# Gated multi-head cross-attention over layer-normalised, masked context with split-precision projections

A Trainium2 kernel in raw Bass, and a series of changes to it. Each change is traced through the code, then its result is given.

The kernel walks 64 slot pairs, each slot being one batch element and one group of four heads. In a typical pair the tensor engine projects keys and values, forms weighted sums for an earlier pair and writes new scores into PSUM banks 0 to 5. The scalar engine evacuates PSUM and applies scale, mask bias and exponential, while the vector engine finds row maxima, subtracts them from `prob` and divides by the denominators. The Pool engine finishes the row statistics and computes chunk sums and the residual additions of all batches but the last. Counting semaphores such as `s_mm`, `s_out`, `sub_done`, `exp_done`, `pv_mm`, `pv_out` and `k_done` order the engines over the rotating buffers `prob`, `kT`, `qT` and `v_sb` and over the banks.

## The inputs

The reference program's inputs, by name, type and shape:

~~~text
x: float32 [32, 112, 512]
ctx_2048: float32 [32, 375, 512]
mask_BxS2_bf1: bool [32, 375]
L0_xattn_Wq: float32 [512, 512]
L0_xattn_Wk: float32 [512, 512]
L0_xattn_Wv: float32 [512, 512]
L0_xattn_Wo: float32 [512, 512]
L0_xattn_ln_gamma: float32 [512]
L0_xattn_ln_beta: float32 [512]
L0_xattn_gate: float32 [1]
~~~

## The kernel

This version passes the check below. Parts that the changes do not touch are left out, as marked.

~~~python
from contextlib import ExitStack
import concourse.bass as bass
from concourse import mybir
F32 = mybir.dt.float32
F32R = mybir.dt.float32r
U8 = mybir.dt.uint8
ALU = mybir.AluOpType
ACT = mybir.ActivationFunctionType
AX = mybir.AxisListType
B, T, S, D = 32, 112, 375, 512
HEADS, HD = 16, 32
KT = D // 128
HC = 128 // HD
ST, SP_ = 3, 125
SE = S + 1
GB = 4
GROUPS = B // GB
GN = GB * T
SLOTS = B * KT
PAIRS = SLOTS // 2
HT = HC * T
BLK = HT // 32
NB = 6
VB = 3
XB = 4
QB = 3
SCALE = float(HD) ** -0.5
EPS = 1e-5
LOWEST = -3e38
WARM_UP = 7
PASSES = ((0, 0), (0, 1), (1, 0))
def xattn(nc, xT, x, ctx, ctxT, mask, wqT, wkT, wvT, woT, gamma, beta, gate, out, row_max):
    es = ExitStack()
    with es:
        def sb(name, shape, dt=F32):
            return es.enter_context(nc.sbuf_tensor(name, shape, dt))
        def sem(name):
            return es.enter_context(nc.semaphore(name))
        w_kvo = [sb(f"w_{w}", [128, 2, KT, D], F32R) for w in "kvo"]
        wk, wv, wo = w_kvo
        WN = KT * D
        QN = KT * T
        STAGED = 2 * GB * QN
        shared_q = sb("shared_q", [128, STAGED + QB * QN + 4 * WN])
        staged = shared_q[:, 0:STAGED].rearrange("p (g b c t) -> p g b c t", g=2, b=GB, c=KT)
        qT = shared_q[:, STAGED:STAGED + QB * QN].rearrange("p (b c t) -> p b c t", b=QB, c=KT)
        raw0 = STAGED + QB * QN
        raw_k, raw_v, raw_o, raw_q = [
            shared_q[:, raw0 + i * WN:raw0 + (i + 1) * WN].rearrange("p (c n) -> p c n", c=KT)
            for i in (1, 2, 3, 0)]
        prob = shared_q[:, raw0:raw0 + NB * ST * HT].rearrange("p (q j n) -> p q j n", q=NB, j=ST)
        q_kept = nc.dram_tensor("q_kept", (GROUPS, 128, GB * QN), F32, kind="Internal").ap()
        XR = 4 * KT * GN
        shared_r = sb("shared_r", [128, XR], F32R)
        behind_r = nc.sbuf_base
        def cut_r(at, *shape):
            n = 1
            for k in shape:
                n *= k
            names = "abcd"[:len(shape)]
            ap = shared_r[:, at:at + n].rearrange(
                f"p ({' '.join(names)}) -> p {' '.join(names)}", **dict(zip(names, shape)))
            return at + n, ap
        at, xr = cut_r(0, 2, 2, KT, GN)
        at, cT = cut_r(0, 2, 2, KT, SE)
        at, oT = cut_r(at, 2, KT, T)
        rest = behind_r - 4 * (XR - at)
        x4 = [nc.alloc_sbuf_tensor_at("x4", [128, HC * ST * BLK], F32, offset=rest),
              sb("x4_odd", [128, HC * ST * BLK])]
        rmax = nc.alloc_sbuf_tensor_at("rmax", [128, 2, ST * BLK], F32,
                                       offset=rest + 4 * HC * ST * BLK)
        sizes = {"v": VB * ST * D, "pv": 8 * T, "den": 4 * T, "kT": 2 * SE, "sum": 2 * HT,
                 "free": 560}
        place, at = {}, 0
        for name, n in sizes.items():
            place[name] = at
            at += n
        shared_f = sb("shared_f", [128, at])
        f_at = nc.sbuf_base - 4 * at
        wq = nc.alloc_sbuf_tensor_at("wq", [128, 2, KT, D], F32R, offset=f_at)
        XRAW = 2 * WN
        def cut_f(name):
            return shared_f[:, place[name]:place[name] + sizes[name]]
        xraw = shared_f[:, XRAW:XRAW + 2 * KT * GN].rearrange("p (g c n) -> p g c n", g=2, c=KT)
        MASK = XRAW + 2 * KT * GN
# ... lines 86 to 91 left out
        psum = cut_f("sum").rearrange("p (q n) -> p q n", q=2)
        rows = sb("rows", [128, ST, D])
        cn = sb("cn", [128, 2 * KT, S])
        xy = sb("xy", [128, XB, D])
        gated = sb("gated", [128, D])
        gbo = sb("gbo", [128, D])
        mean_w = sb("mean_w", [128, 128])
        bv = sb("bv", [128, KT])
        ident = sb("ident", [128, 128])
        ones = sb("ones", [128, HD])
        maskT = sb("maskT", [128, ST, B])
        gam = sb("gam", [128, KT])
        bet = sb("bet", [128, KT])
        gat = sb("gat", [128, 1])
        stats = sb("stats", [128, ST, 6])
        mv = sb("mv", [128, 2, ST, 2])
        half = sb("half", [128, ST])
        vare = sb("vare", [128, ST])
        rs0 = sb("rs0", [128, ST])
        tmp = sb("tmp", [128, ST])
        rstd = sb("rstd", [128, 2, ST])
        top = sb("top", [128, BLK])
        dsum = sb("dsum", [128, BLK])
        rden = sb("rden", [128, BLK])
        rspread = sb("rspread", [128, HT])
        psum_all = es.enter_context(nc.psum_tensor("banks", [128, 8, 512], F32))
        bank = [psum_all[:, i, :] for i in range(8)]
        KB, VO = 6, 7
        spread = bank[0][:, 0:HT]
        last_bank = {2: (bank[3], bank[4]), 3: (bank[5], bank[1])}
        sum_k, sum_v, sum_b, part = gated, xy[:, 0, :], xy[:, 1, :], gbo
        mean_bank = {"k": bank[3], "v": bank[5]}
        bv_bank, bo_bank = bank[4][:, 0:KT], bank[5]
        ld_const = sem("ld_const")
        ld_w = {w: sem(f"ld_w{w}") for w in "kvo"}
        ld_wq = [sem(f"ld_wq{k}") for k in range(KT)]
        ld_x0 = [sem(f"ld_x0{k}") for k in range(KT)]
        ld_xT = [sem(f"ld_xT{i}") for i in range(2)]
        ld_rows = sem("ld_rows")
        ld_ctx = [sem(f"ld_ctx{i}") for i in range(2 * KT)]
        ld_x = [sem(f"ld_x{i}") for i in range(XB)]
        kept = [sem(f"kept{i}") for i in range(2)]
        ld_q = [sem(f"ld_q{i}") for i in range(QB)]
        ld_mask = sem("ld_mask")
        stored = [sem(f"stored{i}") for i in range(XB)]
        ident_done = sem("ident_done")
        ident_step = sem("ident_step")
        pad_done = sem("pad_done")
        wq_hi = sem("wq_hi")
        wq_done = sem("wq_done")
        x0_hi = sem("x0_hi")
# ... lines 143 to 184 left out
        spread_done = sem("spread_done")
        sub_done = sem("sub_done")
        exp_done = sem("exp_done")
        sum_half = sem("sum_half")
        sum_done = sem("sum_done")
        pv_mm = sem("pv_mm")
        pv_out = sem("pv_out")
        dsum_done = sem("dsum_done")
        rden_done = sem("rden_done")
        rspread_done = sem("rspread_done")
        o_norm = sem("o_norm")
        o_hi = sem("o_hi")
        o_done = sem("o_done")
# ... lines 198 to 210 left out
        wT = {"k": wkT, "v": wvT, "o": woT}
        def need(engine, s, value):
            if value > 0:
                engine.wait_ge(s, value)
        def q_bank(g, m):
            return bank[KT + (m + 2) % KT] if g else bank[m]
        def score_place(n, j):
            r = 3 * (n % 2) + j
            if r < 2:
                return (0, 1, 2, 3), (r, r, r, r)
            if r < 4:
                return (0, 1, 4, 5), (r, r, r - 2, r - 2)
            return (2, 3, 4, 5), (r - 2, r - 2, r - 2, r - 2)
        def score_view(n, j):
            banks, places = score_place(n, j)
            at = [512 * b + T * q for b, q in zip(banks, places)]
            whole = psum_all[0:SP_, 0, 0:T]
            return bass.AP(tensor=whole.tensor, offset=at[0],
                           ap=[whole.ap[0], [at[2] - at[0], 2], [512, 2], [1, T]])
        def whole(b):
            return 0 <= b < B - 1
        def pair(m):
            return 0 <= m < PAIRS
        def last_chunk(k):
            return pv[:, ((B - 1) % 2 * KT + k) * T:((B - 1) % 2 * KT + k + 1) * T]
        def load_ctx(queue, m):
            need(queue, c_done, m - 2 * KT + 1)
            queue.dma_start(cn[:, m % (2 * KT), :], ctxT_v[m // KT, :, m % KT, :]) \
                .then_inc(ld_ctx[m % (2 * KT)], 16)
        def load_rows(queue, c):
            need(queue, stats_done, c)
            for part in (slice(0, 120), slice(120, SP_)):
                queue.dma_start(rows[part, :, :], rows_v[c, part, :, :]).then_inc(ld_rows, 16)
        @block.sync
        def _(sync):
            def load_xT(n):
                g = n % 2
                sync.dma_start(xraw[:, g, :, :], xT_v[:, :, n * GN:n * GN + GN]) \
                    .then_inc(ld_xT[g], 16)
            def load_w(w, dst):
                sync.dma_start(dst, wT[w].rearrange("(c p) n -> p c n", p=128)).then_inc(ld_w[w], 16)
            def load_x(c):
                need(sync, stored[c % XB], c // XB * 16)
                sync.dma_start(xy[0:T, c % XB, :], x[c, :, :]).then_inc(ld_x[c % XB], 16)
            def store(c):
                sync.wait_ge(y_done, c + 1)
                sync.dma_start(out[c, :, :], xy[0:T, c % XB, :]).then_inc(stored[c % XB], 16)
            def keep_q(n):
                sync.wait_ge(q_out, n * KT + KT)
                sync.dma_start(q_kept[n, :, :], staged[:, n % 2, :, :, :]
                               .rearrange("p b c t -> p (b c t)")).then_inc(kept[n % 2], 16)
            def load_q(c):
                if c < GB:
                    sync.wait_ge(kept[0], 16)
                if c >= QB:
                    sync.wait_ge(s_mm, 2 * (c - QB) + 2)
                sync.dma_start(qT[:, c % QB, :, :].rearrange("p c t -> p (c t)"),
                               q_kept[c // GB, :, c % GB * QN:c % GB * QN + QN]) \
                    .then_inc(ld_q[c % QB], 16)
# ... lines 270 to 343 left out
        def _(pool):
# ... lines 345 to 352 left out
            def mask_bias():
                pool.wait_ge(mask_out, 1)
                pool.tensor_scalar(maskT[0:SP_, :, :], maskT[0:SP_, :, :], -1.0, 3e38,
                                   ALU.add, ALU.mult).then_inc(mask_step, 1)
                pool.wait_ge(mask_step, 1)
                pool.tensor_scalar(maskT[0:SP_, :, :], maskT[0:SP_, :, :], 3e38, None, ALU.mult) \
                    .then_inc(mask_step, 1)
                pool.wait_ge(mask_step, 2)
            STEPS = 5
            steps = [0]
            def then(ins):
                ins.then_inc(ln_step, 1)
                steps[0] = steps[0] + 1
                pool.wait_ge(ln_step, steps[0])
            def row_statistics(c):
                P = SP_
# ... lines 369 to 380 left out
            def products(dst, raw, factor, s_step, s_ready):
                for k in range(KT):
# ... lines 383 to 387 left out
                    if k > 0:
                        pool.wait_ge(s_step, 2 * k)
                        pool.tensor_tensor(dst[:, :], dst[:, :], part[:, :], ALU.add) \
                            .then_inc(s_step if k < KT - 1 else s_ready, 1)
            def context_lo(m):
                p, k = m // KT % 2, m % KT
                pool.wait_ge(c_hi, m + 1 - KT)
                pool.tensor_tensor(cT[:, p, 1, k, 0:S], cn[:, m % (2 * KT), :],
                                   cT[:, p, 0, k, 0:S].bitcast(F32), ALU.subtract) \
                    .then_inc(c_done, 1)
            def add_bias(c):
                pool.wait_ge(ld_x[c % XB], (c // XB + 1) * 16)
                pool.tensor_tensor(xy[0:T, c % XB, :], xy[0:T, c % XB, :], gbo[0:T, :], ALU.add) \
                    .then_inc(xb_done, 1)
            def result(c):
                pool.wait_ge(xb_done, c + 1)
                pool.wait_ge(y_out, c + 1)
                pool.tensor_tensor(xy[0:T, c % XB, :], xy[0:T, c % XB, :], gated[0:T, :], ALU.add) \
                    .then_inc(y_done, 1)
# ... lines 407 to 416 left out
            def slot_pair(m):
                c, odd = divmod(m, 2)
                if m == 0:
                    mask_bias()
                if pair(m - 2):
                    sum_chunks(2 * m - 4)
                    sum_chunks(2 * m - 3)
                if not odd and m >= 0:
                    if c + 1 < B and c > 0:
                        row_statistics(c + 1)
                    if c > 2:
                        add_bias(c - 3)
                if odd and c > 2:
                    result(c - 3)
                for n in (2 * m + 6, 2 * m + 7):
                    if n < SLOTS:
                        context_lo(n)
# ... lines 434 to 466 left out
        def _(act):
            def load_x0(k):
                act.dma_start(xraw[:, 0, k, :], xT_v[:, k, 0:GN]).then_inc(ld_x0[k], 16)
# ... lines 470 to 479 left out
            def q_group(n):
                if n > 1:
                    act.wait_ge(kept[n % 2], n // 2 * 16)
                for m in range(KT):
                    act.wait_ge(q_mm, n * KT + m + 1)
                    act.activation(staged[:, n % 2, :, m, :], q_bank(n % 2, m)[:, 0:GN]
                                   .rearrange("p (b t) -> p b t", t=T), ACT.Copy).then_inc(q_out, 1)
# ... lines 487 to 494 left out
            def weight_hi(w, raw, dst):
                for k in range(KT):
                    if w == "o":
                        act.wait_ge(ld_w[w], 16)
                    else:
                        act.wait_ge(centred[w], k + 1)
                    act.activation(dst[:, 0, k, :], raw[:, k, :], ACT.Copy).then_inc(w_hi[w], 1)
# ... lines 502 to 521 left out
            def scores_out(n):
                c, u = divmod(n, KT)
                act.wait_ge(s_mm, n // 2 + 1)
                if u == 0:
                    act.wait_ge(rstd_done, c + 1)
                if n == 0:
                    act.wait_ge(mask_step, 2)
                if n < NB:
                    act.wait_ge(low_done, n + 1)
                for j in range(ST):
                    act.activation(prob[0:SP_, n % NB, j, :]
                                   .rearrange("p (a h t) -> p a h t", a=2, h=2),
                                   score_view(n, j), ACT.Identity,
                                   bias=maskT[0:SP_, j, c:c + 1],
                                   scale=rstd[0:SP_, c % 2, j:j + 1]).then_inc(s_out, 1)
            def exponential(n):
                for j in range(ST):
                    act.wait_ge(sub_done, n * ST + j + 1)
                    act.activation(prob[0:SP_, n % NB, j, :], prob[0:SP_, n % NB, j, :],
                                   ACT.Exp, scale=SCALE).then_inc(exp_done, 1)
            def k_out(n):
                act.wait_ge(k_mm, n + 1)
                act.activation(kT[:, n % 2, :], bank[KB][:, 0:SE], ACT.Copy).then_inc(k_done, 1)
            def v_out(c, j, b=VO):
                act.wait_ge(v_mm, c * ST + j + 1)
                if j == 0:
                    act.wait_ge(rstd_done, c + 1)
                act.activation(v_sb[0:SP_, c % VB, j, :], bank[b][0:SP_, :], ACT.Copy,
                               scale=rstd[0:SP_, c % 2, j:j + 1]).then_inc(v_done, 1)
            def high_half(b):
                act.wait_ge(o_norm, b + 1)
                need(act, y_mm, b)
                act.activation(oT[:, 0, :, :].rearrange("p c t -> p (c t)"),
                               pv[:, b % 2 * HT:b % 2 * HT + HT], ACT.Copy).then_inc(o_hi, 1)
            def gated_out(b, at=VO):
                act.wait_ge(y_mm, b + 1)
                need(act, y_done, b)
                act.activation(gated[0:T, :], bank[at][0:T, :], ACT.Copy, scale=gat[0:T, 0:1]) \
                    .then_inc(y_out, 1)
            def last_high(k):
                act.wait_ge(last_norm, k + 1)
                act.activation(oT[:, 0, k, :], last_chunk(k), ACT.Copy).then_inc(last_hi, 1)
            def weighted_out(p, b=KB):
                act.wait_ge(pv_mm, p + 2)
                if p % KT == 0 and p > 0:
                    act.wait_ge(dsum_done, p // KT)
                if p % KT == 0 and p > KT:
                    act.wait_ge(o_done, p // KT - 1)
                to_pv = place["pv"] + p % 8 * T
                step = place["den"] + p % 4 * T - to_pv
                dst = shared_f[:, to_pv:to_pv + 2 * step] \
                    .rearrange("p (a n) -> p a n", a=2)[:, :, 0:2 * T]
                act.activation(dst, bank[b][:, 0:4 * T].rearrange("p (a n) -> p a n", a=2),
                               ACT.Copy).then_inc(pv_out, 2)
            def first_out(m):
                c, odd = divmod(m, 2)
                if not odd:
                    v_out(c, 0)
                elif c < B - 1:
                    v_out(c, 2)
                else:
                    gated_out(c - 3)
            def second_out(m):
                c, odd = divmod(m, 2)
                if not odd:
                    v_out(c, 1)
                if odd and 3 <= c < B - 1:
                    gated_out(c - 3)
            def slot_pair(m):
                c, odd = divmod(m, 2)
                if pair(m):
                    second_out(m)
                if odd and c > 1:
                    high_half(c - 2)
                if pair(m - 3):
                    weighted_out(2 * m - 6)
                if pair(m - 2):
                    exponential(2 * m - 3)
                if m == PAIRS - 1:
                    exponential(SLOTS - 4)
                if pair(m):
                    scores_out(2 * m)
                if pair(m + 1):
                    k_out(2 * m + 2)
                if m == PAIRS - 1:
                    exponential(SLOTS - 3)
                if pair(m):
                    scores_out(2 * m + 1)
                if pair(m + 1):
                    first_out(m + 1)
                if m == -1:
                    act.wait_ge(mask_mm, 1)
                    act.activation(maskT[0:SP_, :, :],
                                   bank[3][0:SP_, 0:ST * B].rearrange("p (j b) -> p j b", j=ST),
                                   ACT.Copy).then_inc(mask_out, 1)
                for n in (2 * m + 6, 2 * m + 7):
                    if n < SLOTS:
                        context_hi(n)
                if pair(m + 1):
                    k_out(2 * m + 3)
                if pair(m - 1) and m < PAIRS - 1:
                    exponential(2 * m - 2)
            for m in range(-1, PAIRS):
                slot_pair(m)
            v_out(B - 1, 2)
            weighted_out(SLOTS - 6, 1)
            gated_out(B - 3, KB)
            high_half(B - 2)
            weighted_out(SLOTS - 4, 2)
            exponential(SLOTS - 2)
            gated_out(B - 2)
            exponential(SLOTS - 1)
            for k in range(KT):
                last_high(k)
        @block.vector
        def _(dve):
            def split(src, hi, lo, s_hi, count, s_done):
                dve.tensor_copy(hi, src).then_inc(s_hi, 1)
                dve.wait_ge(s_hi, count)
                dve.tensor_tensor(lo, src, hi.bitcast(F32), ALU.subtract).then_inc(s_done, 1)
            for k in range(KT):
                dve.wait_ge(ld_x0[k], 16)
                dve.tensor_copy(xr[:, 0, 0, k, :], xraw[:, 0, k, :]).then_inc(x0_hi, 1)
                dve.wait_ge(wq_hi, k + 1)
                dve.tensor_tensor(wq[:, 1, k, :], raw_q[:, k, :], wq[:, 0, k, :].bitcast(F32),
                                  ALU.subtract).then_inc(wq_done, 1)
                dve.wait_ge(x0_hi, k + 1)
                dve.tensor_tensor(xr[:, 0, 1, k, :], xraw[:, 0, k, :],
                                  xr[:, 0, 0, k, :].bitcast(F32), ALU.subtract) \
                    .then_inc(x0_done if k < KT - 1 else xr_done, 1)
            def x_group(n):
                i, g = divmod(n, 2)
                dve.wait_ge(ld_xT[g], (i + g) * 16)
                if n > 1:
                    dve.wait_ge(q_mm, (n - 1) * KT)
                split(xraw[:, g, :, :], xr[:, g, 0, :, :], xr[:, g, 1, :, :], xr_hi, n, xr_done)
            def statistics(c):
                dve.wait_ge(ld_rows, (c + 1) * 32)
                need(dve, rstd_done, c - 1)
                need(dve, stats_done, c)
                for j in range(ST):
                    dve.bn_stats(stats[0:SP_, j, :], rows[0:SP_, j, :]).then_inc(bn_step, 1)
                dve.wait_ge(bn_step, (c + 1) * ST)
                for j in range(ST):
                    last = dve.bn_aggr(mv[0:SP_, c % 2, j, :], stats[0:SP_, j, :])
                last.then_inc(stats_done, 1)
            def weight_lo(w, raw, dst):
                for k in range(KT):
                    dve.wait_ge(w_hi[w], k + 1)
                    dve.tensor_tensor(dst[:, 1, k, :], raw[:, k, :], dst[:, 0, k, :].bitcast(F32),
                                      ALU.subtract).then_inc(w_done[w], 1)
            def scaled_sum(w, raw, dst):
                dve.wait_ge(ld_w[w], 16)
                dve.tensor_scalar(dst[:, :], raw[:, 0, :], gam[:, 0:1], None, ALU.mult) \
                    .then_inc(sum_ready[w], 1)
                for k in range(1, KT):
                    dve.wait_ge(sum_ready[w], k)
                    dve.scalar_tensor_tensor(dst[:, :], raw[:, k, :], gam[:, k:k + 1], dst[:, :],
                                             ALU.mult, ALU.add).then_inc(sum_ready[w], 1)
            def centre(w, raw):
                dve.wait_ge(mean_mm[w], 1)
                if w == "v":
                    dve.wait_ge(b_ready, 1)
                for k in range(KT):
                    dve.scalar_tensor_tensor(raw[:, k, :], raw[:, k, :], gam[:, k:k + 1],
                                             mean_bank[w], ALU.mult, ALU.subtract) \
                        .then_inc(centred[w], 1)
            x_group(1)
            statistics(0)
            dve.wait_ge(ld_const, 48)
            scaled_sum("k", raw_k, sum_k)
            x_group(2)
            scaled_sum("v", raw_v, sum_v)
            centre("k", raw_k)
            x_group(3)
            weight_lo("k", raw_k, wk)
            centre("v", raw_v)
            x_group(4)
            weight_lo("v", raw_v, wv)
            x_group(5)
            weight_lo("o", raw_o, wo)
            statistics(1)
            x_group(6)
            x_group(7)
            dve.wait_ge(q_mm, (GROUPS - 1) * KT)
            for k in range(KT):
                dve.wait_ge(ld_ctx[k], 16)
                dve.tensor_copy(cT[:, 0, 0, k, 0:S], cn[:, k, :]).then_inc(c0_hi, 1)
                dve.wait_ge(c0_hi, k + 1)
                dve.tensor_tensor(cT[:, 0, 1, k, 0:S], cn[:, k, :],
                                  cT[:, 0, 0, k, 0:S].bitcast(F32), ALU.subtract).then_inc(c_done, 1)
            def maxima_of(p):
                return rspread[:, :] if p // 2 == PAIRS - 2 else spread
            def row_maximum(p):
                dve.wait_ge(ld_max[p % 2], (p // 2 + 1) * 16)
                dve.tensor_reduce(top[:, :], x4[p % 2][:, :].rearrange("p (a k) -> p k a", k=BLK),
                                  AX.X, ALU.max).then_inc(top_done, 1)
                dve.wait_ge(top_done, p + 1)
                dve.transpose(maxima_of(p).rearrange("p (k a) -> p k a", a=32),
                              top[:, :].unsqueeze(2).to_broadcast([128, BLK, 32])) \
                    .then_inc(spread_done, 1)
            def quadrant_maxima(n):
                need(dve, max_stored, 16 * (n - 1))
                for j in range(ST):
                    dve.wait_ge(s_out, n * ST + j + 1)
                    last = dve.tensor_reduce(
                        rmax[:, n % 2, BLK * j:BLK * j + BLK],
                        prob[:, n % NB, j, :].rearrange("p (k a) -> p k a", a=32),
                        AX.X, ALU.max, apply_transpose=True)
                last.then_inc(quad_max, 1)
            def subtract_maximum(p):
                dve.wait_ge(spread_done, p + 1)
                for j in range(ST):
                    dve.tensor_tensor(prob[0:SP_, p % NB, j, :], prob[0:SP_, p % NB, j, :],
                                      maxima_of(p)[0:SP_, :], ALU.subtract).then_inc(sub_done, 1)
            def normalise(b):
                dve.wait_ge(pv_out, b * KT + KT)
                dve.tensor_reduce(dsum[:, :], den.rearrange("p (k a) -> p k a", a=32), AX.X, ALU.max,
                                  apply_transpose=True).then_inc(dsum_done, 1)
                dve.wait_ge(dsum_done, b + 1)
                dve.reciprocal(rden[:, :], dsum[:, :]).then_inc(rden_done, 1)
                dve.wait_ge(rden_done, b + 1)
                dve.transpose(rspread[:, :].rearrange("p (k a) -> p k a", a=32),
                              rden[:, :].unsqueeze(2).to_broadcast([128, BLK, 32])) \
                    .then_inc(rspread_done, 1)
                dve.wait_ge(rspread_done, b + 1)
                o = pv[:, b % 2 * HT:b % 2 * HT + HT]
                dve.tensor_tensor(o, o, rspread[:, :], ALU.mult).then_inc(o_norm, 1)
            def low_half(b):
                dve.wait_ge(o_hi, b + 1)
                dve.tensor_tensor(oT[:, 1, :, :].rearrange("p c t -> p (c t)"),
                                  pv[:, b % 2 * HT:b % 2 * HT + HT],
                                  oT[:, 0, :, :].rearrange("p c t -> p (c t)").bitcast(F32),
                                  ALU.subtract).then_inc(o_done, 1)
            def last_divide(k):
                d = den[:, k * T:k * T + T]
                if k < 2:
                    dve.wait_ge(pv_out, SLOTS - 2)
                    dve.reciprocal(d, d).then_inc(last_step, 1)
                    o = last_chunk(k)
                else:
                    dve.wait_ge(pv_mm, SLOTS - KT + k + 1)
                    dve.reciprocal(d, last_bank[k][1][:, 0:T]).then_inc(last_step, 1)
                    o = last_bank[k][0][:, 0:T]
                dve.wait_ge(last_step, k + 1)
                dve.tensor_tensor(last_chunk(k), o, d, ALU.mult).then_inc(last_norm, 1)
            def last_low(k):
                dve.wait_ge(last_hi, k + 1)
                dve.tensor_tensor(oT[:, 1, k, :], last_chunk(k), oT[:, 0, k, :].bitcast(F32),
                                  ALU.subtract).then_inc(last_done, 1)
            def last_result():
                dve.wait_ge(xb_done, B)
                dve.wait_ge(y_mm, B)
                dve.wait_ge(y_done, B - 1)
                y = xy[0:T, (B - 1) % XB, :]
                dve.scalar_tensor_tensor(y, bank[KB][0:T, :], gat[0:T, 0:1], y, ALU.mult, ALU.add) \
                    .then_inc(y_done, 1)
            def without_maximum(p):
                row_maximum(p)
                subtract_maximum(p)
            def slot_pair(m):
                c, odd = divmod(m, 2)
                if odd and c > 1:
                    low_half(c - 2)
                if odd and c + 2 < B and c + 2 > 2:
                    statistics(c + 2)
                if m == 0:
                    statistics(2)
                if not odd and c > 1:
                    normalise(c - 2)
                if m == PAIRS - 1:
                    without_maximum(SLOTS - 4)
                    without_maximum(SLOTS - 3)
                quadrant_maxima(2 * m)
                quadrant_maxima(2 * m + 1)
                if pair(m - 1) and m < PAIRS - 1:
                    without_maximum(2 * m - 2)
                    without_maximum(2 * m - 1)
            for m in range(PAIRS):
                slot_pair(m)
            normalise(B - 2)
            low_half(B - 2)
            without_maximum(SLOTS - 2)
            without_maximum(SLOTS - 1)
            last_divide(0)
            last_divide(1)
# ... lines 808 to 815 left out
        def _(pe):
            def product(dst, pairs, start=True, stop=True):
                for k, (l, m) in enumerate(pairs):
                    last = pe.matmul(dst, l, m, start=(start and k == 0),
                                     stop=(stop and k == len(pairs) - 1))
                return last
            def q_group(n):
                pe.wait_ge(xr_done, n + 1)
# ... lines 824 to 838 left out
            def q_pass(g, k, m, a, c, e):
                return pe.matmul(q_bank(g, m)[:, 0:GN],
                                 wq[:, a, k, 128 * m:128 * m + 128], xr[:, g, c, k, :],
                                 start=(k == 0 and e == 0),
                                 stop=(k == KT - 1 and e == len(PASSES) - 1))
            def mean(w, total, behind_q):
                pe.wait_ge(sum_ready[w], KT)
                pe.wait_ge(q_out, behind_q)
                pe.matmul(mean_bank[w], mean_w[:, :], total[:, :], start=True, stop=True) \
                    .then_inc(mean_mm[w], 1)
            def beta_through_v():
                pe.wait_ge(b_ready, 1)
                for m in range(KT):
                    last = pe.matmul(bv_bank[:, m:m + 1], sum_b[:, 128 * m:128 * m + 128],
                                     ones[:, 0:1], start=True, stop=True)
                last.then_inc(bv_mm, 1)
            def beta_through_o():
                pe.wait_ge(bo_ready, 1)
                pe.wait_ge(q_out, 4 * KT)
                pe.matmul(bo_bank[0:T, :], mean_w[:, 0:T], gated[:, :], start=True, stop=True) \
                    .then_inc(bo_mm, 1)
            def first_q_group():
                for k in range(KT):
                    for e, (a, c) in enumerate(((0, 0), (1, 0), (0, 1))):
# ... lines 863 to 867 left out
                        elif k < KT - 1:
                            pe.wait_ge(x0_done, k + 1)
                        else:
                            pe.wait_ge(xr_done, 1)
                        for m in range(KT):
# ... lines 873 to 876 left out
            for _ in range(WARM_UP):
                pe.matmul(bank[7][:, 0:128], ident[:, :], ident[:, :], start=True, stop=True)
            first_q_group()
            q_group(1)
# ... lines 881 to 889 left out
            def project_k(n):
# ... lines 891 to 897 left out
                if n % 2:
                    pe.wait_ge(k_done, n)
                else:
                    need(pe, k_done, n)
                    need(pe, pv_out, n - 6)
                product(bank[KB][:, 0:SE],
                        [(wk[:, a, k, 128 * u:128 * u + 128], cT[:, c % 2, d, k, :])
                         for k in range(KT) for a, d in PASSES]).then_inc(k_mm, 1)
            def project_v(c, j, b=VO):
                if c == 0 and j == 0:
                    pe.wait_ge(q_out, GROUPS * KT)
                if j == 0 and c > 3:
                    pe.wait_ge(y_out, c - 3)
                elif b == VO:
                    need(pe, v_done, c * ST + j)
                product(bank[b][0:SP_, :],
                        [(cT[:, c % 2, d, k, SP_ * j:SP_ * j + SP_], wv[:, a, k, :])
                         for k in range(KT) for a, d in PASSES]).then_inc(v_mm, 1)
            def output(b, behind_v, at=VO):
                pe.wait_ge(o_done, b + 1)
                pe.wait_ge(v_done, behind_v)
                product(bank[at][0:T, :],
                        [(oT[:, a, k, :], wo[:, d, k, :])
                         for k in range(KT) for a, d in PASSES]).then_inc(y_mm, 1)
            def last_output():
                pe.wait_ge(y_out, B - 2)
                for k in range(KT):
                    for e, (a, d) in enumerate(PASSES):
                        if e == 0:
                            pe.wait_ge(last_hi, k + 1)
                        if a == 1:
                            pe.wait_ge(last_done, k + 1)
                        last = pe.matmul(bank[KB][0:T, :], oT[:, a, k, :], wo[:, d, k, :],
                                         start=(k == 0 and e == 0),
                                         stop=(k == KT - 1 and e == len(PASSES) - 1))
                last.then_inc(y_mm, 1)
            def scores(n):
                c, u = divmod(n, KT)
                pe.wait_ge(k_done, n + 1)
                if u == 0:
                    pe.wait_ge(ld_q[c % QB], (c // QB + 1) * 16)
                if n % 2 == 0:
                    need(pe, s_out, n * ST)
                    need(pe, sub_done, (n - 2) * ST)
                for j in range(ST):
                    banks, places = score_place(n, j)
                    if n % 2 and j == 1:
                        pe.wait_ge(s_row, n // 2 + 1)
                    for h in range(HC):
                        part = slice(HD * h, HD * h + HD)
                        last = pe.matmul(bank[banks[h]][0:SP_, T * places[h]:T * places[h] + T],
                                         kT[part, n % 2, SP_ * j:SP_ * j + SP_],
                                         qT[part, c % QB, u, :], start=True, stop=True)
                    if n % 2 == 0 and j == 1:
                        last.then_inc(s_row, 1)
                if n % 2:
                    last.then_inc(s_mm, 1)
            def weighted(p, j, dst):
                c, u = divmod(p, KT)
                for h in range(HC):
                    col = HD * (HC * u + h)
                    pe.matmul(dst[HD * h:HD * h + HD, :], v_sb[0:SP_, c % VB, j, col:col + HD],
                              prob[0:SP_, p % NB, j, T * h:T * h + T],
                              start=(j == 0), stop=(j == ST - 1))
            def denominator(term, dst, start, stop):
                for h in range(HC):
                    last = pe.matmul(dst[HD * h:HD * h + HD, :], ones[0:SP_, :],
                                     term[0:SP_, T * h:T * h + T], start=start, stop=stop)
                return last
            def weighted_sums(p, to):
                pe.wait_ge(v_done, (p // KT + 1) * ST)
                pe.wait_ge(exp_done, (p + 2) * ST)
                for q in range(2):
                    for j in range(ST):
                        weighted(p + q, j, to[:, q * T:q * T + T])
                for q in range(2):
                    pe.wait_ge(sum_done, p + q + 1)
                    denominator(psum[:, q, :], to[:, (2 + q) * T:(3 + q) * T], True, True) \
                        .then_inc(pv_mm, 1)
            def last_weighted_sums(p):
                to, to_den = last_bank[p % KT]
                for j in range(ST):
                    pe.wait_ge(exp_done, p * ST + j + 1)
                    weighted(p, j, to[:, 0:T])
                    last = denominator(prob[:, p % NB, j, :], to_den[:, 0:T], j == 0, j == ST - 1)
                last.then_inc(pv_mm, 1)
            def transpose_mask():
                pe.wait_ge(mask_f_done, 1)
                for j in range(ST):
                    last = pe.transpose(bank[3][0:SP_, B * j:B * j + B],
                                        mask_f[0:B, SP_ * j:SP_ * j + SP_], ident[0:B, 0:B])
                last.then_inc(mask_mm, 1)
            def slot_pair(m):
                c, odd = divmod(m, 2)
                project_k(2 * m)
                if not odd:
                    project_v(c, 0)
                elif c < B - 1:
                    project_v(c, 2)
                else:
                    output(c - 3, c * ST + 2)
                if m == 0:
                    transpose_mask()
                project_k(2 * m + 1)
                if not odd:
                    project_v(c, 1)
                if odd and 3 <= c < B - 1:
                    output(c - 3, c * ST + ST)
                if pair(m - 3):
                    pe.wait_ge(k_done, 2 * m + 2)
                    weighted_sums(2 * m - 6, bank[KB])
                if m == 0:
                    pe.wait_ge(mask_out, 1)
                scores(2 * m)
                scores(2 * m + 1)
            pe.wait_ge(q_out, (GROUPS - 1) * KT + 2)
            for m in range(PAIRS):
                slot_pair(m)
            pe.wait_ge(y_out, B - 3)
            project_v(B - 1, 2)
            pe.wait_ge(s_out, SLOTS * ST)
            weighted_sums(SLOTS - 6, bank[1])
            pe.wait_ge(pv_out, SLOTS - 6)
            output(B - 3, B * ST - 1, KB)
            weighted_sums(SLOTS - 4, bank[2])
            output(B - 2, B * ST)
            last_weighted_sums(SLOTS - 2)
            pe.wait_ge(pv_out, SLOTS - KT)
            last_weighted_sums(SLOTS - 1)
            last_output()
def kernel(x, ctx_2048, mask_BxS2_bf1, L0_xattn_Wq, L0_xattn_Wk, L0_xattn_Wv, L0_xattn_Wo,
           L0_xattn_ln_gamma, L0_xattn_ln_beta, L0_xattn_gate):
    import numpy as np
    import concourse.bacc as bacc
    from concourse.bass_utils import run_bass_kernel_spmd
    x = np.ascontiguousarray(x)
    arrays = {
        "in_xT": np.ascontiguousarray(x.reshape(B * T, D).T),
        "in_x": x,
        "in_ctx": np.ascontiguousarray(ctx_2048),
        "in_ctxT": np.ascontiguousarray(np.asarray(ctx_2048).transpose(0, 2, 1)),
        "in_mask": np.ascontiguousarray(mask_BxS2_bf1).view(np.uint8),
        "in_wqT": np.ascontiguousarray(np.asarray(L0_xattn_Wq).T),
        "in_wkT": np.ascontiguousarray(np.asarray(L0_xattn_Wk).T),
        "in_wvT": np.ascontiguousarray(np.asarray(L0_xattn_Wv).T),
        "in_woT": np.ascontiguousarray(np.asarray(L0_xattn_Wo).T),
        "in_gamma": np.ascontiguousarray(np.asarray(L0_xattn_ln_gamma).reshape(KT, 128).T),
        "in_beta": np.ascontiguousarray(np.asarray(L0_xattn_ln_beta).reshape(KT, 128).T),
        "in_gate": np.ascontiguousarray(L0_xattn_gate),
    }
    nc = bacc.Bacc("TRN2", target_bir_lowering=False, num_devices=1)
    args = [nc.dram_tensor(n, a.shape, mybir.dt.from_np(a.dtype), kind="ExternalInput").ap()
            for n, a in arrays.items()]
    out = nc.dram_tensor("out", (B, T, D), F32, kind="ExternalOutput").ap()
    row_stats = nc.dram_tensor("row_stats", (B, 2 * S), F32, kind="Internal").ap()
    xattn(nc, *args, out, row_stats)
    return run_bass_kernel_spmd(nc, [arrays], core_ids=[0]).results[0]["out"]
~~~

## The check

Each version is built for the chip and then run in the instruction-level simulator with its race detector on. The run must end, and the outputs must be finite and agree with the reference within bounds. A version can fail by a data race (a PSUM bank conflict among them), a semaphore race, a deadlock, NaN or inf, wrong values, a read of memory that it has not written, or a refusal by the build. The simulator fills memory that was never written with NaN and refuses most reads of bytes that still belong to an earlier tile.

## Change 1, to the kernel above

~~~diff
--- before.py
+++ after.py
@@ -601,13 +601,12 @@
                     exponential(SLOTS - 4)
                 if pair(m):
                     scores_out(2 * m)
-                if pair(m + 1):
-                    k_out(2 * m + 2)
                 if m == PAIRS - 1:
                     exponential(SLOTS - 3)
                 if pair(m):
                     scores_out(2 * m + 1)
                 if pair(m + 1):
+                    k_out(2 * m + 2)
                     first_out(m + 1)
                 if m == -1:
                     act.wait_ge(mask_mm, 1)
@@ -717,7 +716,7 @@
                 dve.tensor_reduce(top[:, :], x4[p % 2][:, :].rearrange("p (a k) -> p k a", k=BLK),
                                   AX.X, ALU.max).then_inc(top_done, 1)
                 dve.wait_ge(top_done, p + 1)
-                dve.transpose(maxima_of(p).rearrange("p (k a) -> p k a", a=32),
+                dve.transpose(spread.rearrange("p (k a) -> p k a", a=32),
                               top[:, :].unsqueeze(2).to_broadcast([128, BLK, 32])) \
                     .then_inc(spread_done, 1)
             def quadrant_maxima(n):
~~~

The scalar engine now runs `k_out(2 * m + 2)` after `scores_out(2 * m + 1)`, and the transpose in `row_maximum` writes `spread` for every slot. Two things are to be checked: whether `subtract_maximum` reads, for every slot, the buffer that `row_maximum` wrote for it, and whether the transposes into `spread` for `SLOTS - 4` and `SLOTS - 3` are ordered against the other accesses of `bank[0]`.

`maxima_of(p)` still returns `rspread` where `p // 2 == PAIRS - 2`, that is for `p` = 124 and 125. `subtract_maximum` reads through `maxima_of`, while `row_maximum` now transposes into `spread`. For these two slots the subtraction takes the reciprocals that `normalise(29)` left in `rspread`. That fault spoils values.

`spread` is `bank[0][:, 0:HT]`. In slot pair 63 the vector engine calls `without_maximum(SLOTS - 4)` before `quadrant_maxima(126)`, so its latest `s_out` wait covers slot 125. On the tensor engine `scores(126)` needs `sub_done` at 124 * 3 = 372, reached by slot 123, and `s_out` at 378, reached by slot 125. `scores(127)` adds `k_done` at 128 and, for `j` = 0, writes `bank[0]` from column 336.

Neither side waits for the other around the transpose of slot 124. The Trainium skill's page "PSUM — Partial Sum Buffer" lets no two engines use one bank and quadrant at once, so the run stops at this collision, before the finished outputs can be compared.

Verdict: it fails with a data race.

Result: the version failed with a data race.

~~~text
PsumBankConflict: PSUM bank conflict (core 0): DVE WRITE(banks) and the earlier PE WRITE(banks) both use PSUM bank 0, partitions 0-31, and nothing orders them: the earlier instruction is PE instruction #6902 and engine DVE is only synchronized with PE instructions through #6857. Two engines may not access one 2048-byte PSUM bank within the same 32-partition quadrant at the same time, reads included and whether or not their bytes overlap (here partitions 0-124 on PE and 0-127 on DVE): the bank is one single-ported RAM per partition and the hardware does not arbitrate. On trn2 the NEFF runs to completion and NRT reports TRAINIUM_NC_ERROR_TYPE_PSUM_COLLISION (NRT_EXEC_COMPLETED_WITH_ERR, code 1004), a colliding read can return corrupted data and a colliding Activation or DVE write is mostly dropped; measured for every pairing of a PE write, an Activation read or write and a DVE read or write in one block, clean across quadrants and across banks. Order the two with a semaphore wait, or put them on different banks. (neuron-cc's scheduler fences such pairs, in a pass concourse does not run; Tile serializes the accesses to each PSUM bank.)
[cut]
~~~

## Change 2, to the kernel above

~~~diff
--- before.py
+++ after.py
@@ -113,12 +113,11 @@
         top = sb("top", [128, BLK])
         dsum = sb("dsum", [128, BLK])
         rden = sb("rden", [128, BLK])
-        rspread = sb("rspread", [128, HT])
+        spread = sb("spread", [128, HT])
         psum_all = es.enter_context(nc.psum_tensor("banks", [128, 8, 512], F32))
         bank = [psum_all[:, i, :] for i in range(8)]
         KB, VO = 6, 7
-        spread = bank[0][:, 0:HT]
-        last_bank = {2: (bank[3], bank[4]), 3: (bank[5], bank[1])}
+        last_bank = {2: (bank[2], bank[3]), 3: (bank[4], bank[5])}
         sum_k, sum_v, sum_b, part = gated, xy[:, 0, :], xy[:, 1, :], gbo
         mean_bank = {"k": bank[3], "v": bank[5]}
         bv_bank, bo_bank = bank[4][:, 0:KT], bank[5]
@@ -601,13 +600,12 @@
                     exponential(SLOTS - 4)
                 if pair(m):
                     scores_out(2 * m)
-                if pair(m + 1):
-                    k_out(2 * m + 2)
                 if m == PAIRS - 1:
                     exponential(SLOTS - 3)
                 if pair(m):
                     scores_out(2 * m + 1)
                 if pair(m + 1):
+                    k_out(2 * m + 2)
                     first_out(m + 1)
                 if m == -1:
                     act.wait_ge(mask_mm, 1)
@@ -624,10 +622,10 @@
             for m in range(-1, PAIRS):
                 slot_pair(m)
             v_out(B - 1, 2)
-            weighted_out(SLOTS - 6, 1)
+            weighted_out(SLOTS - 6, 0)
             gated_out(B - 3, KB)
             high_half(B - 2)
-            weighted_out(SLOTS - 4, 2)
+            weighted_out(SLOTS - 4, 1)
             exponential(SLOTS - 2)
             gated_out(B - 2)
             exponential(SLOTS - 1)
@@ -710,14 +708,12 @@
                 dve.wait_ge(c0_hi, k + 1)
                 dve.tensor_tensor(cT[:, 0, 1, k, 0:S], cn[:, k, :],
                                   cT[:, 0, 0, k, 0:S].bitcast(F32), ALU.subtract).then_inc(c_done, 1)
-            def maxima_of(p):
-                return rspread[:, :] if p // 2 == PAIRS - 2 else spread
             def row_maximum(p):
                 dve.wait_ge(ld_max[p % 2], (p // 2 + 1) * 16)
                 dve.tensor_reduce(top[:, :], x4[p % 2][:, :].rearrange("p (a k) -> p k a", k=BLK),
                                   AX.X, ALU.max).then_inc(top_done, 1)
                 dve.wait_ge(top_done, p + 1)
-                dve.transpose(maxima_of(p).rearrange("p (k a) -> p k a", a=32),
+                dve.transpose(spread[:, :].rearrange("p (k a) -> p k a", a=32),
                               top[:, :].unsqueeze(2).to_broadcast([128, BLK, 32])) \
                     .then_inc(spread_done, 1)
             def quadrant_maxima(n):
@@ -733,7 +729,7 @@
                 dve.wait_ge(spread_done, p + 1)
                 for j in range(ST):
                     dve.tensor_tensor(prob[0:SP_, p % NB, j, :], prob[0:SP_, p % NB, j, :],
-                                      maxima_of(p)[0:SP_, :], ALU.subtract).then_inc(sub_done, 1)
+                                      spread[0:SP_, :], ALU.subtract).then_inc(sub_done, 1)
             def normalise(b):
                 dve.wait_ge(pv_out, b * KT + KT)
                 dve.tensor_reduce(dsum[:, :], den.rearrange("p (k a) -> p k a", a=32), AX.X, ALU.max,
@@ -741,12 +737,12 @@
                 dve.wait_ge(dsum_done, b + 1)
                 dve.reciprocal(rden[:, :], dsum[:, :]).then_inc(rden_done, 1)
                 dve.wait_ge(rden_done, b + 1)
-                dve.transpose(rspread[:, :].rearrange("p (k a) -> p k a", a=32),
+                dve.transpose(spread[:, :].rearrange("p (k a) -> p k a", a=32),
                               rden[:, :].unsqueeze(2).to_broadcast([128, BLK, 32])) \
                     .then_inc(rspread_done, 1)
                 dve.wait_ge(rspread_done, b + 1)
                 o = pv[:, b % 2 * HT:b % 2 * HT + HT]
-                dve.tensor_tensor(o, o, rspread[:, :], ALU.mult).then_inc(o_norm, 1)
+                dve.tensor_tensor(o, o, spread[:, :], ALU.mult).then_inc(o_norm, 1)
             def low_half(b):
                 dve.wait_ge(o_hi, b + 1)
                 dve.tensor_tensor(oT[:, 1, :, :].rearrange("p c t -> p (c t)"),
@@ -938,9 +934,10 @@
                     pe.wait_ge(ld_q[c % QB], (c // QB + 1) * 16)
                 if n % 2 == 0:
                     need(pe, s_out, n * ST)
-                    need(pe, sub_done, (n - 2) * ST)
                 for j in range(ST):
                     banks, places = score_place(n, j)
+                    if n % 2 == 0 and j == 2:
+                        need(pe, sub_done, (n - 2) * ST)
                     if n % 2 and j == 1:
                         pe.wait_ge(s_row, n // 2 + 1)
                     for h in range(HC):
~~~

The change makes `spread` one SBUF buffer for maxima and reciprocals, renumbers `last_bank` and the banks passed to `weighted_out`, and moves `k_out` and the `sub_done` wait in `scores` later. Two things are to be checked: whether each closing `weighted_out` reads the bank its `weighted_sums` fills, and whether score matmuls issued before the `sub_done` wait overwrite nothing still in use.

The tensor engine's close still has `weighted_sums(SLOTS - 6, bank[1])` and `weighted_sums(SLOTS - 4, bank[2])`, while the scalar engine reads with `weighted_out(SLOTS - 6, 0)` and `weighted_out(SLOTS - 4, 1)`. The `pv_mm` waits, 124 and 126, count finished sums and name no bank. `bank[0]` holds raw scores: slot 126 in columns 0 to 335 and slot 127 from 336. They are copied into `pv` and `den` as slots 122 and 123, half of batch 30. `bank[1]` holds the sums of slots 122 and 123, which become slots 124 and 125 of batch 31. The true sums in `bank[2]` are not read, and `last_weighted_sums(126)` overwrites their first 112 columns. No engine writes either bank while it is read, so nothing collides.

In `scores`, even `n` writes banks 0 to 3 for `j` 0 and 1 before the `sub_done` wait. `s_out` at `n * ST` already shows every earlier score read, and `spread` is now in SBUF, so nothing live is overwritten. `normalise` and `output` still build batch 30, and `last_divide` and `last_output` batch 31, from the wrong banks.

Verdict: it gives wrong values.

Result: the version gave wrong values.

~~~text
output 0 (32, 112, 512): relative error 3.549e-02 (under 2e-2 is asked for); farthest at (30, 37, 22): 1.0371980667114258 for -1.0175727605819702
~~~

## Change 3, to the kernel above

~~~diff
--- before.py
+++ after.py
@@ -113,12 +113,11 @@
         top = sb("top", [128, BLK])
         dsum = sb("dsum", [128, BLK])
         rden = sb("rden", [128, BLK])
-        rspread = sb("rspread", [128, HT])
+        spread = sb("spread", [128, HT])
         psum_all = es.enter_context(nc.psum_tensor("banks", [128, 8, 512], F32))
         bank = [psum_all[:, i, :] for i in range(8)]
         KB, VO = 6, 7
-        spread = bank[0][:, 0:HT]
-        last_bank = {2: (bank[3], bank[4]), 3: (bank[5], bank[1])}
+        last_bank = {2: (bank[2], bank[3]), 3: (bank[4], bank[5])}
         sum_k, sum_v, sum_b, part = gated, xy[:, 0, :], xy[:, 1, :], gbo
         mean_bank = {"k": bank[3], "v": bank[5]}
         bv_bank, bo_bank = bank[4][:, 0:KT], bank[5]
@@ -601,13 +600,12 @@
                     exponential(SLOTS - 4)
                 if pair(m):
                     scores_out(2 * m)
-                if pair(m + 1):
-                    k_out(2 * m + 2)
                 if m == PAIRS - 1:
                     exponential(SLOTS - 3)
                 if pair(m):
                     scores_out(2 * m + 1)
                 if pair(m + 1):
+                    k_out(2 * m + 2)
                     first_out(m + 1)
                 if m == -1:
                     act.wait_ge(mask_mm, 1)
@@ -624,10 +622,10 @@
             for m in range(-1, PAIRS):
                 slot_pair(m)
             v_out(B - 1, 2)
-            weighted_out(SLOTS - 6, 1)
+            weighted_out(SLOTS - 6, 0)
             gated_out(B - 3, KB)
             high_half(B - 2)
-            weighted_out(SLOTS - 4, 2)
+            weighted_out(SLOTS - 4, 1)
             exponential(SLOTS - 2)
             gated_out(B - 2)
             exponential(SLOTS - 1)
@@ -710,14 +708,12 @@
                 dve.wait_ge(c0_hi, k + 1)
                 dve.tensor_tensor(cT[:, 0, 1, k, 0:S], cn[:, k, :],
                                   cT[:, 0, 0, k, 0:S].bitcast(F32), ALU.subtract).then_inc(c_done, 1)
-            def maxima_of(p):
-                return rspread[:, :] if p // 2 == PAIRS - 2 else spread
             def row_maximum(p):
                 dve.wait_ge(ld_max[p % 2], (p // 2 + 1) * 16)
                 dve.tensor_reduce(top[:, :], x4[p % 2][:, :].rearrange("p (a k) -> p k a", k=BLK),
                                   AX.X, ALU.max).then_inc(top_done, 1)
                 dve.wait_ge(top_done, p + 1)
-                dve.transpose(maxima_of(p).rearrange("p (k a) -> p k a", a=32),
+                dve.transpose(spread[:, :].rearrange("p (k a) -> p k a", a=32),
                               top[:, :].unsqueeze(2).to_broadcast([128, BLK, 32])) \
                     .then_inc(spread_done, 1)
             def quadrant_maxima(n):
@@ -733,7 +729,7 @@
                 dve.wait_ge(spread_done, p + 1)
                 for j in range(ST):
                     dve.tensor_tensor(prob[0:SP_, p % NB, j, :], prob[0:SP_, p % NB, j, :],
-                                      maxima_of(p)[0:SP_, :], ALU.subtract).then_inc(sub_done, 1)
+                                      spread[0:SP_, :], ALU.subtract).then_inc(sub_done, 1)
             def normalise(b):
                 dve.wait_ge(pv_out, b * KT + KT)
                 dve.tensor_reduce(dsum[:, :], den.rearrange("p (k a) -> p k a", a=32), AX.X, ALU.max,
@@ -741,12 +737,12 @@
                 dve.wait_ge(dsum_done, b + 1)
                 dve.reciprocal(rden[:, :], dsum[:, :]).then_inc(rden_done, 1)
                 dve.wait_ge(rden_done, b + 1)
-                dve.transpose(rspread[:, :].rearrange("p (k a) -> p k a", a=32),
+                dve.transpose(spread[:, :].rearrange("p (k a) -> p k a", a=32),
                               rden[:, :].unsqueeze(2).to_broadcast([128, BLK, 32])) \
                     .then_inc(rspread_done, 1)
                 dve.wait_ge(rspread_done, b + 1)
                 o = pv[:, b % 2 * HT:b % 2 * HT + HT]
-                dve.tensor_tensor(o, o, rspread[:, :], ALU.mult).then_inc(o_norm, 1)
+                dve.tensor_tensor(o, o, spread[:, :], ALU.mult).then_inc(o_norm, 1)
             def low_half(b):
                 dve.wait_ge(o_hi, b + 1)
                 dve.tensor_tensor(oT[:, 1, :, :].rearrange("p c t -> p (c t)"),
@@ -938,7 +934,6 @@
                     pe.wait_ge(ld_q[c % QB], (c // QB + 1) * 16)
                 if n % 2 == 0:
                     need(pe, s_out, n * ST)
-                    need(pe, sub_done, (n - 2) * ST)
                 for j in range(ST):
                     banks, places = score_place(n, j)
                     if n % 2 and j == 1:
@@ -1016,13 +1011,12 @@
             pe.wait_ge(y_out, B - 3)
             project_v(B - 1, 2)
             pe.wait_ge(s_out, SLOTS * ST)
-            weighted_sums(SLOTS - 6, bank[1])
+            weighted_sums(SLOTS - 6, bank[0])
             pe.wait_ge(pv_out, SLOTS - 6)
             output(B - 3, B * ST - 1, KB)
-            weighted_sums(SLOTS - 4, bank[2])
+            weighted_sums(SLOTS - 4, bank[1])
             output(B - 2, B * ST)
             last_weighted_sums(SLOTS - 2)
-            pe.wait_ge(pv_out, SLOTS - KT)
             last_weighted_sums(SLOTS - 1)
             last_output()
 def kernel(x, ctx_2048, mask_BxS2_bf1, L0_xattn_Wq, L0_xattn_Wk, L0_xattn_Wv, L0_xattn_Wo,
~~~

The change puts maxima and reciprocals in one SBUF `spread`, renumbers the closing banks, runs `k_out` later, and drops the `sub_done` wait in `scores` and the final `pv_out` wait. Two things are to be checked: whether every bank written by `scores` and `last_weighted_sums` is free under the remaining waits, and whether each value in `spread` is consumed before `row_maximum` or `normalise` overwrites it.

For even `n`, `scores` waits `s_out` at `n * ST`, so `scores_out` has read every earlier slot from banks 0 to 5. The two slots of a pair use separate columns in `score_place`, and `s_mm` comes after both. The vector engine no longer touches these banks in the slot pairs, because `spread` is in SBUF. At the close, `s_out` at 384 precedes `weighted_sums` into banks 0 and 1, which `weighted_out` reads as 0 and 1. `last_weighted_sums` uses banks 2 and 3, then 4 and 5, which no `weighted_out` reads. `last_divide(2)` reads banks 2 and 3 after `pv_mm` 127, while slot 127 goes to other banks. `k_out(2 * m + 2)` now follows `scores_out(2 * m + 1)`, which from slot 6 on waits only for the `s_mm` count that `scores_out(2 * m)` already had.

Only the vector engine uses `spread`. `row_maximum` overwrites it after `top_done`, `normalise` after `rden_done`, each raised by an instruction queued behind the previous reads. That queue is strict FIFO by the Trainium skill's page "PSUM — Partial Sum Buffer", so those reads are over. `spread_done` and `rspread_done` hold each reader until its own value is written.

Verdict: it passes the check.

Result: the version passed the check.
